# A change to a kernel

A Trainium2 kernel in raw Bass. Each change is traced through the code before it is run; then its result is given, and at the end why.

## The inputs

From the reference program:

~~~python
kernel_name = 'mk_gps_d2_gnn_r8_18c931'
~~~

The reference program's inputs, by name, type and shape:

~~~text
x: float32 [6250, 256]
src: int32 [100000]
dst: int32 [100000]
edge_weight: float32 [100000]
L0_gnn_W_l: float32 [256, 256]
L0_gnn_b_l: float32 [256]
L0_gnn_W_r: float32 [256, 256]
L0_gnn_b_r: float32 [256]
L0_gnn_att: float32 [8, 32]
L0_gnn_bias: float32 [256]
L0_mix_Wq: float32 [256, 256]
L0_mix_bq: float32 [256]
L0_mix_Wk: float32 [256, 256]
L0_mix_bk: float32 [256]
L0_mix_Wv: float32 [256, 256]
L0_mix_bv: float32 [256]
L0_mix_Wfc: float32 [256, 256]
L0_mix_bfc: float32 [256]
L0_ffn_Wg: float32 [256, 8]
L0_ffn_bg: float32 [8]
L0_ffn_W1: float32 [8, 256, 512]
L0_ffn_b1: float32 [8, 512]
L0_ffn_W2: float32 [8, 512, 256]
L0_ffn_b2: float32 [8, 256]
L1_gnn_W1: float32 [256, 64]
L1_gnn_b1: float32 [64]
L1_gnn_W2: float32 [64, 256]
L1_gnn_b2: float32 [256]
L1_mix_w_qkv: float32 [256, 768]
L1_mix_b_qkv: float32 [768]
L1_mix_kln_g: float32 [32]
L1_mix_kln_b: float32 [32]
L1_mix_vln_g: float32 [32]
L1_mix_vln_b: float32 [32]
L1_mix_w1: float32 [256, 256]
L1_mix_b1: float32 [256]
L1_mix_w2: float32 [256, 256]
L1_mix_b2: float32 [256]
L1_ffn_gate_w: float32 [256, 8]
L1_ffn_gate_b: float32 [8]
L1_ffn_w1: float32 [8, 256, 1024]
L1_ffn_b1: float32 [8, 1024]
L1_ffn_w2: float32 [8, 1024, 256]
L1_ffn_b2: float32 [8, 256]
~~~

## The kernel

This version passes the check below. Parts that the changes do not touch are left out, as marked.

~~~python
from contextlib import ExitStack
import numpy as np
import concourse.bass as bass
from concourse import mybir
ALU = mybir.AluOpType
ACT = mybir.ActivationFunctionType
AX = mybir.AxisListType
F32 = mybir.dt.float32
# ... lines 9 to 14 stand in the diff
E = 100000
H = 8
# ... lines 17 to 19 left out
LAST = N - (NB - 1) * P
NP = NB * P
NT = (E + P - 1) // P
EP = NT * P
GS = 8
BANKS = 8
NG = (NT + NB - 1 + GS - 1) // GS
NG += NG % 2
NS = NG * GS
SJ = (NS + P - 1) // P
TJ = (NT + P - 1) // P
TG = (NT + GS - 1) // GS
RING = 96
SPAD = SJ * P
LW = D + H
AW = D + H + 2
CH = P // H
CS = NS // CH
CL = CS * P
MASKED = -1.0e30
# ... lines 40 to 42 left out
MH = 64
# ... lines 44 to 54 left out
TW = D + 2
assert NS % CH == 0 and LAST < P and NB % 7 == 0
assert GS == 8 and RING % GS == 0 and 2 * NB * NE <= NS and 2 * NB * MH + RING * MH <= 2 * CL and TG == 2 * NB and NG > TG
class Chain:
    def __init__(self, eng, sem):
        self.eng, self.sem, self.base, self.n, self.first = eng, sem, 0, 0, 0
    def did(self, ins):
        ins.then_inc(self.sem, 1)
        self.n += 1
    def sync(self):
        self.eng.wait_ge(self.sem, self.base + self.n)
    def begin(self, per):
        self.first, self.per, self.n = self.base + self.n, per, 0
    def at(self, k):
        self.base, self.n = self.first + k * self.per, 0
# ... lines 70 to 83 stand in the diff
    for k in range(first * unroll):
        emit(k)
    if last > first:
        with eng.Fori(first, last) as i:
            for j in range(unroll):
                for lag, work, _ in stages:
                    work(i * unroll + (j - lag), (j - lag) % unroll, i + (j - lag) // unroll)
    for k in range(last * unroll, count + most):
        emit(k)
# ... lines 93 to 96 left out
def end_stage(nc, m):
    nc.clear_and_free_semaphores(m.live)
    m.live.clear()
    nc.all_engine_barrier()
def edge_steps(nc, m, a):
    with ExitStack() as ctx:
        def sb(name, shape, dt=F32):
            return ctx.enter_context(nc.sbuf_tensor("es_" + name, shape, dt))
        def ps(name):
            return ctx.enter_context(nc.psum_tensor("es_" + name, [P, 512], F32))
        pads = sb("pads", [1, 2, EP - E], I32)
        padw = sb("padw", [1, EP - E])
        ends = sb("ends", [1, 2, NT], I32)
        endb = sb("endb", [1, 2, NT], I32)
        endf = sb("endf", [1, 2, NT])
        zero = m.big0[0:1, 5 * SPAD + 2 * NT:5 * SPAD + 3 * NT]
        inc = m.big0[0:1, 5 * SPAD + 3 * NT:5 * SPAD + 4 * NT]
        row = sb("row", [1, 2, NT])
        ones = sb("ones", [1, P])
# ... lines 116 to 121 stand in the diff
        qsel = sb("qsel", [P, SJ])
        breal = sb("breal", [P, SJ])
# ... lines 124 to 135 left out
        fd = m.big0[:, 2 * SPAD:3 * SPAD].rearrange("p (j e) -> p j e", e=P)
        fl = m.big0[:, 3 * SPAD:4 * SPAD].rearrange("p (j e) -> p j e", e=P)
        flb = m.flb
        bank = [ps(f"bank{i}") for i in range(4)]
        copied, padset = m.sem("es_copied"), m.sem("es_padset")
        padded, endsin, planned = m.sem("es_padded"), m.sem("es_endsin"), m.sem("es_planned")
        spread, spreadback, ioted = m.sem("es_spread"), m.sem("es_spreadback"), m.sem("es_ioted")
        rowsin, floats = m.sem("es_rowsin"), m.sem("es_floats")
        m.rowed = nc.alloc_semaphore(name="rowed")
        m.stored, m.keyed = nc.alloc_semaphore(name="stored"), nc.alloc_semaphore(name="keyed")
# ... lines 146 to 152 stand in the diff
        x = m.big1[:, 0:NB * D].rearrange("p (b d) -> p b d", d=D)
        xpad, xin = m.sem("es_xpad"), m.sem("es_xin")
        with nc.Block(no_gpsimd_drain=True) as block:
            @block.sync
            def _(sp):
                tiles = a["dst"][0:(NT - 1) * P].rearrange("(t e) -> e t", e=P)
                sp.dma_start(ends[:, 0, 0:NT - 1], tiles[0:1, :], allow_slow_non_contiguous=True).then_inc(endsin, 16)
                sp.dma_start(ends[:, 1, 0:NT - 1], tiles[P - 1:P, :], allow_slow_non_contiguous=True).then_inc(endsin, 16)
                sp.dma_start(ends[:, 0, NT - 1:NT], a["dst"][(NT - 1) * P:(NT - 1) * P + 1].rearrange("(a n) -> a n", a=1)).then_inc(endsin, 16)
# ... lines 162 to 169 left out
                sp.wait_ge(padded, 48)
                sp.dma_start(ts[:, 0:TJ - 1, :], m.src_p[0:(TJ - 1) * P * P].rearrange("(j p e) -> p j e", p=P, e=P)).then_inc(tilesin, 16)
# ... lines 172 to 179 stand in the diff
                sp.dma_start(m.stab_d.rearrange("(j p) -> p j", p=P), sint[:, :], allow_slow_non_contiguous=True).then_inc(stored, 16)
                sp.wait_ge(planned, 5)
# ... lines 182 to 187 stand in the diff
                for q in range(4):
# ... lines 189 to 193 left out
            def _(pool):
                nc.gpsimd.memset(m.ident[:, :], 0.0).then_inc(identset, 1)
                pool.wait_ge(identset, 1)
# ... lines 197 to 207 left out
                for j in range(SJ):
                    at = bass.IndirectOffsetOnAxis(ap=tidx[:, j:j + 1], axis=0)
# ... lines 210 to 215 stand in the diff
                nc.vector.memset(tsf[:, TJ - 1, :], 0.0).then_inc(tilesf, 1)
                nc.vector.memset(x[:, NB - 1, :], 0.0).then_inc(xpad, 1)
                c.did(nc.vector.memset(ends[:, 1, NT - 1:NT], N))
# ... lines 219 to 222 left out
                c.did(nc.vector.memset(ones[:, :], 1.0))
# ... lines 224 to 322 left out
            def _(pe):
# ... lines 324 to 333 left out
                for q in range(8):
                    rows = (fs, fl, rw, tsf)[q // 2]
# ... lines 336 to 374 left out
def projection_weights(nc, m, ctx):
    def sb(name, shape):
        return ctx.enter_context(nc.sbuf_tensor("pn_" + name, shape, F32))
# ... lines 378 to 390 left out
def project_nodes(nc, m, a):
    with ExitStack() as ctx:
        def sb(name, shape, dt=F32):
            return ctx.enter_context(nc.sbuf_tensor("pn_" + name, shape, dt))
        x = m.big1[:, 0:NB * D].rearrange("p (b d) -> p b d", d=D)
        xr = m.big0[:, 0:NB * LW].rearrange("p (b d) -> p b d", d=LW)
# ... lines 397 to 401 left out
        attl = sb("attl", [P, KC, H])
# ... lines 403 to 414 stand in the diff
            @block.sync
            def _(sp):
                sp.wait_ge(m.stored, 64)
                sp.dma_start(m.btab, m.btab_d[0:NS].rearrange("(a n) -> a n", a=1)).then_inc(m.stored, 16)
                sp.dma_start(m.stab, m.stab_d[0:NS].rearrange("(a n) -> a n", a=1)).then_inc(m.stored, 16)
                sp.dma_start(m.ptab, m.ptab_d[0:NS].rearrange("(a n) -> a n", a=1)).then_inc(m.stored, 16)
                ends_of_groups = m.need_d[0:NS].rearrange("(g k) -> k g", k=GS)[GS - 1:GS, :]
# ... lines 422 to 430 left out
                pipeline(sp, NB, 2, (0, store_xt), (0, store_xl))
                for u in range(2):
                    sp.wait_ge(xt_stored[u], 16 * ((NB + 1 - u) // 2))
# ... lines 434 to 439 stand in the diff
                pool.wait_ge(s["masked"], 1)
# ... lines 441 to 445 left out
            @block.vector
# ... lines 447 to 453 stand in the diff
                                                  ALU.mult, ALU.mult))
                    for w in range(2):
                        c.did(nc.vector.tensor_scalar(bwide[:, w, q, :], m.iota[:, :], 0.0, bcol[:, w, q:q + 1],
# ... lines 457 to 462 stand in the diff
                        c.did(nc.vector.tensor_copy(wt[:, q, D:LW], bank[w][:, H * q:H * q + H]))
                    c.did(nc.vector.tensor_copy(bt[:, D:LW], bank[w][:, H * KC:H * KC + H]))
                c.sync()
                nc.vector.memset(m.tmp0[:, 0:1], 0.0).then_inc(s["foldedback"], 1)
# ... lines 467 to 472 stand in the diff
                    xk = x[:, k, :] if isinstance(k, int) else x[:, bass.ds(k, 1), :].rearrange("p a d -> p (a d)")
                    nc.vector.tensor_scalar(xn[:, u, 0:D], xk, m.mean[:, bass.ds(k, 1)], m.rstd[:, bass.ds(k, 1)],
                                            ALU.subtract, ALU.mult).then_inc(s["xn_ready"], 1)
                def evacuate(k, u, r):
# ... lines 477 to 479 left out
                    nc.vector.tensor_tensor(xls[:, u, :], xl_ps[u][:, 0:LW], bl[:, :], ALU.add).then_inc(s["xl_back"], 1)
                    dve.wait_ge(s["xr_made"], k + 1)
# ... lines 482 to 487 stand in the diff
                ins.then_inc(s["consts"], 1)
            @block.scalar
            def _(act):
                finish_stats(None, act, 1, nc, m, st, None, s["var"], s["std"])
                def evacuate(k, u, r):
                    act.wait_ge(s["xt_made"], k + 1)
                    if at_least(k, 2):
                        act.wait_ge(s["xr_made"], k - 1)
# ... lines 496 to 501 stand in the diff
                for w, wt in enumerate((wlt, wrt)):
# ... lines 503 to 511 left out
                def turn(k, u, r):
# ... lines 513 to 527 left out
                def gram(k, u, r):
                    rows = LAST if isinstance(k, int) and k == NB - 1 else P
                    first, final = isinstance(k, int) and k == 0, isinstance(k, int) and k == NB - 1
# ... lines 531 to 533 left out
                    last.then_inc(s["gram_made"], 1)
                pe.wait_ge(s["onesset"], 1)
                pipeline(pe, NB, 2, (0, turn), (0, gram), (1, project))
def score_edges(nc, m, a):
    with ExitStack() as ctx:
        def sb(name, shape, dt=F32):
            return ctx.enter_context(nc.sbuf_tensor("se_" + name, shape, dt))
        def ps(name, shape, dt=F32):
# ... lines 542 to 548 stand in the diff
        z = sb("z", [P, 2, GS, LW])
        w = sb("w", [P, 2, 2, D])
        attb = sb("attb", [P, D])
        ZB = 3
# ... lines 553 to 562 stand in the diff
            def _(pool):
                nc.gpsimd.iota(place[:, :], [[0, 1]], base=0, channel_multiplier=1,
                               allow_small_or_imprecise_dtypes=True).then_inc(s["placed"], 1)
                for h in range(2 * NG):
                    u, r = h % 4, h // 4
                    if h >= 4:
                        pool.wait_ge(landed[u], 16 * HS * r)
                        pool.wait_ge(s["z_ready"], 2 * h - 6)
# ... lines 571 to 593 left out
            def _(dve):
                dve.wait_ge(s["att_in"], 16)
                nc.vector.tensor_scalar(scaled[:, 0:D], attb[:, :], 1 - SLOPE, None, ALU.mult).then_inc(s["att_scaled"], 1)
# ... lines 597 to 609 left out
                def weigh(q, n, i):
# ... lines 611 to 613 left out
                    if at_least(q, 2):
                        dve.wait_ge(s["totalled"], q - 1)
                    nc.vector.scalar_tensor_tensor(w[:, v % 2, :, :], z[:, u, k:k + 2, 0:D], 0.0, wide,
                                                   ALU.max, ALU.mult).then_inc(s["weighed"], 1)
                def total(q, n, i):
                    v = n % (2 * GP)
                    dve.wait_ge(s["weighed"], q + 1)
                    nc.vector.tensor_reduce(m.ex[:, bass.ds(q * 2 * H, 2 * H)],
                                            w[:, v % 2, :, :].rearrange("p k (h c) -> p (k h) c", h=H), AX.X, ALU.add)\
                        .then_inc(s["totalled"], 1)
                def scores(q, n, i):
                    v, r = n % (2 * GP), ZB * i + n // (2 * GP)
                    if v % GP != GP - 1:
                        return
                    u, g = v // GP, 2 * r + v // GP
# ... lines 629 to 635 stand in the diff
                act.wait_ge(s["placed"], 1)
                def spread(g, u, r):
                    act.wait_ge(locals_in[u], 16 * (r + 1))
                    if at_least(g, 2):
                        act.wait_ge(s["z_made"], GP * (g - 1))
                    row = oht[:, u, :, :].rearrange("p k n -> p (k n)")
                    nc.scalar.activation(row, dlb[:, u, :], ACT.Abs, bias=place[:, 0:1], scale=-1.0).then_inc(s["oh_apart"], 1)
                    act.wait_ge(s["oh_apart"], g + 1)
                    nc.scalar.activation(row, row, ACT.Relu, bias=m.ones[:, 0:1], scale=-1.0).then_inc(s["oht_ready"], 1)
# ... lines 645 to 656 left out
            def _(pe):
                blocks = []
                def expand(q, n, j):
# ... lines 660 to 662 left out
                    pe.wait_ge(s["oht_ready"], g + 1)
                    if at_least(q, ZB):
                        pe.wait_ge(s["z_ready"], q - (ZB - 1))
                    if v % 2 == 0:
                        blocks[:] = blocks_of(nc, m, mybir.EngineType.PE, q * 2, 4)
                    for i in range(2):
                        last = nc.tensor.matmul(z_ps[n % ZB][:, i, 0:LW], oht[:, u, k + i, :], of_block(m.xr, blocks[2 * (v % 2) + i]),
                                                start=True, stop=True)
                    last.then_inc(s["z_made"], 1)
                pipeline(pe, NS // 2, ZB * 2 * GP, (0, expand))
def normalise_edges(nc, m, a):
# ... lines 674 to 686 stand in the diff
        bfc, t1, extra = sb("bfc", [P, D]), sb("t1", [P, KC, D]), sb("extra", [P, D])
        fold = [ctx.enter_context(nc.psum_tensor(f"ne_fold{i}", [P, 512], F32)) for i in range(4)]
# ... lines 689 to 695 stand in the diff
        assert CS % 4 == 0
        with nc.Block() as block:
            @block.gpsimd
            def _(pool):
                nc.gpsimd.memset(blank[:, :, 0:RW - 1], 0.0).then_inc(s["blank"], 1)
                nc.gpsimd.memset(blank[:, :, RW - 1:RW], 1.0e6).then_inc(s["blank"], 1)
# ... lines 702 to 723 left out
            def _(sp):
# ... lines 725 to 731 left out
                sp.wait_ge(s["blank"], 2)
                slots = m.buf1_d.rearrange("(q p b) d -> q p b d", p=P, b=16)
                for q in range(NE * CT // 16):
                    sp.dma_start(slots[q], blank[:, :, :].to_broadcast([P, 16, RW])).then_inc(s["blanked"], 16)
                for e in range(2):
                    sp.dma_start(m.y0_d[e * NP + N:(e + 1) * NP, :], blank[0:NP - N, 0, 0:D]).then_inc(s["blanked"], 16)
                sp.wait_ge(s["blanked"], NE * CT + 32)
            @block.vector
# ... lines 740 to 824 stand in the diff
                act.wait_ge(s["sums_made"], 1)
# ... lines 826 to 842 left out
            def _(pe):
# ... lines 844 to 863 left out
                def fold_out():
# ... lines 865 to 873 left out
                                             start=(h == 0), stop=(h == KC - 1))
# ... lines 875 to 895 stand in the diff
                    pe.wait_ge(s["exped"], min(4, (512 * (q + 1) * 4 - 1) // CL + 1))
                    for i in range(4):
                        j = 4 * q + i
                        last = nc.tensor.transpose(bank[q % 4][:, i * P:(i + 1) * P], al[:, j * P:(j + 1) * P], m.ident[:, :])
                    last.then_inc(s["unturned"], 1)
def aggregate_edges(nc, m, a):
    with ExitStack() as ctx:
        def sb(name, shape, dt=F32):
            return ctx.enter_context(nc.sbuf_tensor("ae_" + name, shape, dt))
# ... lines 905 to 908 left out
        sums = ctx.enter_context(nc.psum_tensor("ae_sums", [P, BANKS, 512], F32))
# ... lines 910 to 915 left out
        def exps(g):
            return m.ex[:, bass.ds(g * GS * H, GS * H)].rearrange("p (k h) -> p k h", h=H)
        with nc.Block() as block:
# ... lines 919 to 948 left out
                    nc.gpsimd.tensor_tensor(x, x, exps(g).unsqueeze(3).to_broadcast([P, GS, H, HC]), ALU.mult).then_inc(s["scaled"], 1)
                pipeline(pool, NG, U, (0, scale))
            @block.vector
            def _(dve):
# ... lines 953 to 955 left out
                for k in range(NB):
                    if k % 7 == 0:
                        ends = last_steps(nc, m, mybir.EngineType.DVE, k, 7)
                    done = sums[:, k % BANKS, 0:AW]
# ... lines 960 to 971 left out
            def _(pe):
# ... lines 973 to 978 left out
                def total(g, w, r):
# ... lines 980 to 1001 left out
def expert_loads0(m, a):
    part = lambda c: slice(c * P, (c + 1) * P)
    first = [(m.w1_0[:, c, e * F0:(e + 1) * F0], a["L0_ffn_W1"][e, part(c), :]) for c in range(KC) for e in range(NE)]
    second = [(m.w2_0[c][:, e * D:(e + 1) * D], a["L0_ffn_W2"][e, part(c), :]) for c in range(F0 // P) for e in range(NE)]
    return first + second
def attend_and_route0(nc, m, a):
    with ExitStack() as ctx:
        def sb(name, shape, dt=F32):
            return ctx.enter_context(nc.sbuf_tensor("ar_" + name, shape, dt))
# ... lines 1011 to 1017 left out
        best, least, sf = sb("best", [P, G]), sb("least", [P, G]), sb("sf", [P, 2, G])
# ... lines 1019 to 1021 left out
        token, tri, blank = sb("token", [P, NB]), sb("tri", [P, P]), sb("blank", [P, TW])
        tiles, tint, ends = sb("tiles", [P, NE]), sb("tint", [P, NE], I32), sb("ends", [1, NE], I32)
        base, step = sb("base", [P, NE + 1]), sb("step", [P, NE + 1])
        spare = m.big0[:, (KC + 1) * NE * F0:(KC + 1) * NE * F0 + (NE + 1) * T0]
        reached = spare.rearrange("p (e j) -> p e j", e=NE + 1)
        rows = best
        xs = [xs3[:, u, :] for u in range(3)] + [m.b2_0[:, u, :] for u in range(4)]
        xm = [xm3[:, u, :] for u in range(3)] + [m.b2_0[:, 4 + u, :] for u in range(4)]
        bank = [ctx.enter_context(nc.psum_tensor(f"ar_bank{i}", [P, 512], F32)) for i in range(8)]
# ... lines 1031 to 1316 left out
def experts0(nc, m, a):
    with ExitStack() as ctx:
        def sb(name, shape, dt=F32):
            return ctx.enter_context(nc.sbuf_tensor("e0_" + name, shape, dt))
# ... lines 1321 to 1324 left out
        which, idx = sb("which", [P, T0, 2]), sb("idx", [P, T0, 2], U32)
        ht, y = sb("ht", [P, 2, FC, UN]), sb("y", [P, 2, 2, D])
        bank = [ctx.enter_context(nc.psum_tensor(f"e0_bank{i}", [P, 512], F32)) for i in range(8)]
# ... lines 1328 to 1437 left out
def combine_and_project(nc, m, a):
    with ExitStack() as ctx:
        def sb(name, shape, dt=F32):
            return ctx.enter_context(nc.sbuf_tensor("cp_" + name, shape, dt))
# ... lines 1442 to 1446 left out
        bank = [ctx.enter_context(nc.psum_tensor(f"cp_bank{i}", [P, 512], F32)) for i in range(6)]
# ... lines 1448 to 1555 left out
def convolve(nc, m, a, which):
    with ExitStack() as ctx:
        def sb(name, shape, dt=F32):
            return ctx.enter_context(nc.sbuf_tensor(f"v{which}_" + name, shape, dt))
        NR = NG // 2
        rows = m.big0[:, 2 * NB * MH:2 * NB * MH + RING * MH].rearrange("p (r n) -> p r n", n=MH)
        oh = sb("oh", [P, 2, GS, P])
        xt = sb("xt", [P, D])
        bank = [ctx.enter_context(nc.psum_tensor(f"v{which}_bank{i}", [P, 512], F32)) for i in range(8)]
# ... lines 1565 to 1722 left out
                            V.tensor_tensor(part(m.agg, c), part(m.agg, c), dinv(c), ALU.mult).then_inc(s["scaled"], 1)
# ... lines 1724 to 1861 left out
def finish_and_route1(nc, m, a):
    with ExitStack() as ctx:
        def sb(name, shape, dt=F32):
            return ctx.enter_context(nc.sbuf_tensor("fr_" + name, shape, dt))
# ... lines 1866 to 1871 left out
        best, least, sf = sb("best", [P, G]), sb("least", [P, G]), sb("sf", [P, G])
# ... lines 1873 to 1876 left out
        bank = [ctx.enter_context(nc.psum_tensor(f"fr_bank{i}", [P, 512], F32)) for i in range(8)]
# ... lines 1878 to 1889 left out
        with nc.Block(no_gpsimd_drain=True) as block:
# ... lines 1891 to 2050 left out
            def _(act):
# ... lines 2052 to 2054 left out
                def turned(k):
# ... lines 2056 to 2089 left out
            def _(pe):
                def turn(k):
# ... lines 2092 to 2148 left out
def experts1(nc, m, a):
    with ExitStack() as ctx:
        def sb(name, shape, dt=F32):
            return ctx.enter_context(nc.sbuf_tensor("e1_" + name, shape, dt))
        FC, UT = F1 // P, CT // 2
# ... lines 2154 to 2163 left out
        consts, bad = sb("consts", [P, 3]), sb("bad", [P, 3, UT, D], mybir.dt.uint8)
        bank = [ctx.enter_context(nc.psum_tensor(f"e1_bank{i}", [P, 512], F32)) for i in range(8)]
# ... lines 2166 to 2170 left out
        with nc.Block(no_gpsimd_drain=True) as block:
# ... lines 2172 to 2201 left out
            def _(dve):
                V = nc.vector
                def turned(j, v, r):
# ... lines 2205 to 2254 left out
            def _(pe):
                def turn(j, v, r):
# ... lines 2257 to 2287 left out
def memory(nc, ctx):
    m = Chip()
    def sb(name, shape, dt=F32):
        return ctx.enter_context(nc.sbuf_tensor(name, shape, dt))
# ... lines 2292 to 2294 left out
    def sem(name):
        m.live.append(nc.alloc_semaphore(name=name))
        return m.live[-1]
    m.sem = sem
    m.src_p, m.dst_p, m.w_p = dram("src_p", [EP], I32), dram("dst_p", [EP], I32), dram("w_p", [EP])
    m.btab_d, m.key_d = dram("btab_d", [SPAD], I32), dram("key_d", [SPAD, P])
    m.dlr_d = dram("dlr_d", [SPAD, P], BF16)
    m.xnt_d, m.xl_d = dram("xnt_d", [NB, P, D]), dram("xl_d", [NB, P, LW])
    m.ident, m.iota, m.ones = sb("ident", [P, P]), sb("iota", [P, P]), sb("ones", [P, P])
    tabs = sb("tabs", [4, NS], I32)
    m.btab, m.stab, m.need, m.ptab = tabs[0:1, :], tabs[1:2, :], tabs[2:3, 0:NG], tabs[3:4, :]
    m.last = sb("last", [1, NB], I32)
# ... lines 2307 to 2319 left out
    m.ex = sb("ex", [P, NS * H])
# ... lines 2321 to 2327 left out
    m.big0, m.big1 = sb("big0", [P, 2 * CL]), sb("big1", [P, 2 * CL + 8])
# ... lines 2329 to 2331 left out
def build(nc, a, out):
    with ExitStack() as ctx:
        m = memory(nc, ctx)
        m.out = out
        with ExitStack() as proj:
            projection_weights(nc, m, proj)
# ... lines 2338 to 2350 stand in the diff
            attend_and_route0(nc, m, a)
            experts0(nc, m, a)
        combine_and_project(nc, m, a)
        end_stage(nc, m)
        for which in range(2):
            convolve(nc, m, a, which)
            end_stage(nc, m)
# ... lines 2358 to 2362 left out
    for name, turned in TURNED.items():
# ... lines 2364 to 2377 left out
~~~

## The check

Each version is built for the chip and then run in the instruction-level simulator with its race detector on. The run must end, and the outputs must be finite and agree with the reference within bounds. A version can fail by a data race, a semaphore race, a deadlock, NaN or inf, wrong values, a read of memory that it has not written, or a refusal by the build. The simulator fills memory that was never written with NaN and refuses most reads of bytes that still belong to an earlier tile.

## Change 1, to the kernel above

~~~diff
--- before.py
+++ after.py
@@ -9,6 +9,7 @@
 BF16 = mybir.dt.bfloat16
 I32 = mybir.dt.int32
 U32 = mybir.dt.uint32
+U8 = mybir.dt.uint8
 P = 128
 N = 6250
 D = 256
@@ -70,14 +71,16 @@
     def end(self, steps):
         assert self.n == self.per, (self.n, self.per)
         self.base, self.n = self.first + steps * self.per, 0
-def pipeline(eng, count, unroll, *stages):
+def pipeline(eng, count, unroll, *stages, head=0, within=None):
     stages = [(stage + (count,))[0:3] for stage in stages]
     most = max(lag for lag, _, _ in stages)
     def emit(k):
         for lag, work, n in stages:
             if 0 <= k - lag < n:
                 work(k - lag, (k - lag) % unroll, (k - lag) // unroll)
-    first = -(-most // unroll) + 1
+        if within is not None and k < head * unroll:
+            within(k)
+    first = max(-(-most // unroll) + 1, head)
     last = min(n for _, _, n in stages) // unroll
     if last - first < 2:
         first = last = 0
@@ -116,6 +119,8 @@
         bc = m.big0[:, 5 * SPAD:5 * SPAD + 2 * NT].rearrange("p (a t) -> p a t", a=2)
         tio = m.ex[:, 0:NT]
         junk = m.ex[:, NT:2 * NT]
+        inside = m.ex[:, 2 * NT:2 * NT + SPAD].rearrange("p (j e) -> p j e", e=P)
+        runs = m.ex[:, 2 * NT + SPAD:2 * NT + 2 * SPAD].rearrange("p (j e) -> p j e", e=P)
         sval = sb("sval", [P, SJ])
         cnt = sb("cnt", [P, SJ])
         tsel = sb("tsel", [P, SJ])
@@ -146,7 +151,7 @@
         m.weighted = nc.alloc_semaphore(name="weighted")
         stored = m.stored
         turned, turnedback, chain = m.sem("es_turned"), m.sem("es_turnedback"), m.sem("es_chain")
-        identset = m.sem("es_identset")
+        identset, told = m.sem("es_identset"), m.sem("es_told")
         tilesin, tilesf = m.sem("es_tilesin"), m.sem("es_tilesf")
         reached, reachback = m.sem("es_reached"), m.sem("es_reachback")
         ndst = NT // 2
@@ -172,8 +177,6 @@
                 sp.dma_start(ts[0:NT - (TJ - 1) * P, TJ - 1, :], m.src_p[(TJ - 1) * P * P:EP].rearrange("(p e) -> p e", e=P)).then_inc(tilesin, 16)
                 sp.wait_ge(planned, 2)
                 sp.dma_start(m.btab_d.rearrange("(j p) -> p j", p=P), bint[:, :], allow_slow_non_contiguous=True).then_inc(stored, 16)
-                sp.wait_ge(floats, 1)
-                sp.dma_start(m.key_d.rearrange("(j p) e -> p j e", p=P), fd[:, :, :]).then_inc(m.keyed, 16)
                 sp.wait_ge(planned, 3)
                 sp.dma_start(m.ptab_d.rearrange("(j p) -> p j", p=P), pint[:, :], allow_slow_non_contiguous=True).then_inc(stored, 16)
                 sp.wait_ge(planned, 4)
@@ -182,6 +185,8 @@
                 sp.dma_start(m.need_d.rearrange("(j p) -> p j", p=P), nint[:, :], allow_slow_non_contiguous=True).then_inc(stored, 16)
                 sp.wait_ge(floats, 4)
                 sp.dma_start(m.dlr_d.rearrange("(j p) e -> p j e", p=P), flb[:, :, :]).then_inc(m.rowed, 16)
+                sp.wait_ge(told, 4)
+                sp.dma_start(m.key_d.rearrange("(j p) e -> p j e", p=P), runs[:, :, :]).then_inc(m.keyed, 16)
             @block.scalar
             def _(act):
                 act.wait_ge(xpad, 1)
@@ -210,6 +215,14 @@
                     for rows, table in ((rs, m.src_p), (rd, m.dst_p), (rw, m.w_p)):
                         nc.gpsimd.indirect_dma_start(rows[:, j, :], None, table.rearrange("(t e) -> t e", e=P), at)\
                             .then_inc(rowsin, 16)
+                pool.wait_ge(floats, 3)
+                nc.gpsimd.tensor_scalar(inside[:, :, :], fl[:, :, :], 0.0, float(P - 1), ALU.max, ALU.min).then_inc(told, 1)
+                pool.wait_ge(told, 1)
+                nc.gpsimd.tensor_tensor(runs[:, :, :], fl[:, :, :], inside[:, :, :], ALU.subtract).then_inc(told, 1)
+                pool.wait_ge(told, 2)
+                nc.gpsimd.tensor_scalar(runs[:, :, :], runs[:, :, :], 8192.0, None, ALU.mult).then_inc(told, 1)
+                pool.wait_ge(told, 3)
+                nc.gpsimd.tensor_tensor(runs[:, :, :], runs[:, :, :], fd[:, :, :], ALU.add).then_inc(told, 1)
             @block.vector
             def _(dve):
                 c = Chain(dve, chain)
@@ -403,12 +416,13 @@
         xn = sb("xn", [P, 2, D + 1])
         xt = sb("xt", [P, 2, D])
         xls = sb("xls", [P, 2, LW])
+        small, empty = sb("small", [P, NS]), sb("empty", [P, NS])
         bank = [ctx.enter_context(nc.psum_tensor(f"pn_bank{i}", [P, 512], F32)) for i in range(8)]
         xt_ps, xl_ps, xr_ps, gram_ps = bank[0:2], bank[2:4], bank[4:6], bank[6:8]
         m.live += [m.stored, m.keyed, m.weighted, m.rowed]
         names = ("masked attset folded foldedback var std "
                  "xn_ready xn_free xt_made xt_ready xt_bank xt_used xtst0 xtst1 xl_made xr_made xl_back xr_back "
-                 "xlst0 xlst1 gram_made onesset chain consts").split()
+                 "xlst0 xlst1 gram_made onesset chain consts w ln").split()
         s = {n: m.sem("pn_" + n) for n in names}
         xt_stored, xl_stored = [s["xtst0"], s["xtst1"]], [s["xlst0"], s["xlst1"]]
         with nc.Block() as block:
@@ -434,6 +448,7 @@
                     sp.wait_ge(xl_stored[u], 16 * ((NB + 1 - u) // 2))
                 sp.wait_ge(m.stored, 128)
                 sp.wait_ge(m.rowed, 16)
+                sp.wait_ge(m.keyed, 16)
             @block.gpsimd
             def _(pool):
                 nc.gpsimd.memset(attm[:, :, :], 1.0).then_inc(s["masked"], 1)
@@ -447,7 +462,6 @@
             def _(dve):
                 c = Chain(dve, s["chain"])
                 dve.wait_ge(m.weighted, 16 * 9)
-                dve.wait_ge(m.keyed, 16)
                 dve.wait_ge(s["masked"], 3)
                 for q in range(KC):
                     c.did(nc.vector.tensor_scalar(attl[:, q, :], attm[:, q, :], attc[:, q:q + 1], SLOPE,
@@ -457,6 +471,9 @@
                                                       ALU.mult, ALU.add))
                 c.sync()
                 nc.vector.memset(m.ones[:, :], 1.0).then_inc(s["attset"], 1)
+                lw = m.w[:, 0:NS]
+                c.did(nc.vector.tensor_scalar(small[:, :], lw, 2.0 ** -60, None, ALU.is_lt))
+                c.did(nc.vector.tensor_scalar(empty[:, :], lw, 0.0, MASKED, ALU.is_le, ALU.mult))
                 dve.wait_ge(s["folded"], 1)
                 for w, (wt, bt) in enumerate(((wl, bl), (wr, br))):
                     for q in range(KC):
@@ -467,6 +484,13 @@
                 dve.wait_ge(s["foldedback"], 1)
                 finish_stats(dve, None, 0, nc, m, st, c, s["var"], s["std"])
                 nc.vector.memset(xn[:, :, D:D + 1], 1.0).then_inc(s["onesset"], 1)
+                scaled = m.ex[:, 0:NS]
+                c.did(nc.vector.tensor_scalar(scaled, small[:, :], 2.0 ** 60, 1.0, ALU.mult, ALU.add))
+                c.sync()
+                c.did(nc.vector.tensor_tensor(lw, scaled, lw, ALU.mult))
+                c.sync()
+                nc.vector.tensor_scalar(lw, lw, 2.0 ** -63, None, ALU.max).then_inc(s["w"], 1)
+                c.did(nc.vector.scalar_tensor_tensor(empty[:, :], small[:, :], -60.0 * float(np.log(2.0)), empty[:, :], ALU.mult, ALU.add))
                 def normalise(k, u, r):
                     if at_least(k, 2):
                         dve.wait_ge(s["gram_made"], k - 1)
@@ -482,6 +506,9 @@
                     nc.vector.tensor_tensor(xr[:, bass.ds(k, 1), :].rearrange("p a d -> p (a d)"), xr_ps[u][:, 0:LW], br[:, :],
                                             ALU.add).then_inc(s["xr_back"], 1)
                 pipeline(dve, NB, 2, (0, normalise), (2, evacuate))
+                dve.wait_ge(s["ln"], 1)
+                c.sync()
+                c.did(nc.vector.tensor_tensor(lw, empty[:, :], lw, ALU.add))
                 dve.wait_ge(s["gram_made"], NB)
                 for q in range(KC):
                     ins = nc.vector.tensor_copy(m.gram[:, q, :], gram_ps[q][:, 0:D + 1])
@@ -496,6 +523,8 @@
                         act.wait_ge(xt_stored[u], 16 * r)
                     nc.scalar.copy(xt[:, u, :], xt_ps[u][:, 0:D]).then_inc(s["xt_ready"], 1)
                 pipeline(act, NB, 2, (0, evacuate))
+                act.wait_ge(s["w"], 1)
+                nc.scalar.activation(m.w[:, 0:NS], m.w[:, 0:NS], ACT.Ln).then_inc(s["ln"], 1)
             @block.tensor
             def _(pe):
                 pe.wait_ge(s["attset"], 1)
@@ -542,7 +571,7 @@
             return ctx.enter_context(nc.psum_tensor("se_" + name, shape, dt))
         GP = GS // 2
         HS = GS // 2
-        xj = m.big1[:, CL:CL + 2 * GS * LW].rearrange("p (u k d) -> p u k d", u=2, k=GS)
+        xj = m.big1[:, P + CL:P + CL + 2 * GS * LW].rearrange("p (u k d) -> p u k d", u=2, k=GS)
         half_of = lambda u: xj[:, u // 2, (u % 2) * HS:(u % 2 + 1) * HS, :]
         dlb, place = sb("dlb", [P, 2, GS * P], BF16), sb("place", [P, 1])
         oht = sb("oht", [P, 2, GS, P])
@@ -553,10 +582,10 @@
         z_ps = [ps(f"z_ps{i}", [P, 2, 512]) for i in range(ZB)]
         scaled = ps("scaled", [P, 512])
         s = {n: m.sem("se_" + n) for n in
-             "xj0 xj1 xj2 xj3 st0 st1 st2 st3 att_in att_scaled dl0 dl1 placed oh_apart oht_ready z_made z_ready weighed totalled al_ready keys".split()}
+             "xj0 xj1 xj2 xj3 st0 st1 st2 st3 att_in att_scaled dl0 dl1 placed oh_apart oht_ready z_made z_ready weighed totalled al_ready keys matched".split()}
         locals_in = [s["dl0"], s["dl1"]]
         landed, stored = [s[f"xj{u}"] for u in range(4)], [s[f"st{u}"] for u in range(4)]
-        key = m.big1[:, 0:CL]
+        key = m.big1[:, P:P + CL]
         table = m.xl_d.rearrange("b p d -> (b p) d")
         with nc.Block() as block:
             @block.gpsimd
@@ -629,7 +658,34 @@
                     dve.wait_ge(s["totalled"], q + 1)
                     ex = m.ex[:, bass.ds(g * GS * H, GS * H)].rearrange("p (k h) -> p k h", h=H)
                     nc.vector.tensor_tensor(ex, ex, z[:, u, :, D:LW], ALU.add).then_inc(s["al_ready"], 1)
-                pipeline(dve, NS // 2, ZB * 2 * GP, (0, add), (1, weigh), (2, total), (3, scores))
+                pieces, head = CL // 512, 7
+                def mark_runs(q):
+                    k = q - (head * ZB * 2 * GP - 3 * pieces)
+                    if k < 0:
+                        return
+                    kind, o = k // pieces, k % pieces * 512
+                    if k == 0:
+                        dve.wait_ge(s["keys"], 16 * CH)
+                        nc.vector.tensor_copy(m.ends[:, 0:1], key[:, 0:1]).then_inc(s["matched"], 1)
+                        nc.vector.tensor_copy(m.ends[:, 1:2], key[:, CL - 1:CL]).then_inc(s["matched"], 1)
+                    if kind == 0:
+                        n = min(512, CL - 1 - o)
+                        nc.vector.tensor_tensor(m.run[:, o + 1:o + 1 + n], key[:, o + 1:o + 1 + n], key[:, o:o + n],
+                                                ALU.is_equal).then_inc(s["matched"], 1)
+                    elif kind == 1:
+                        if k == pieces:
+                            dve.wait_ge(s["matched"], pieces + 2)
+                        nc.vector.tensor_scalar(m.first[:, o:o + 512], key[:, o:o + 512], m.ends[:, 0:1], None, ALU.is_equal).then_inc(s["matched"], 1)
+                        if k == pieces:
+                            nc.vector.memset(m.run[:, 0:1], 1.0).then_inc(s["matched"], 1)
+                            nc.vector.memset(m.run[:, CL:CL + 1], 1.0).then_inc(s["matched"], 1)
+                    else:
+                        dve.wait_ge(s["matched"], k + 4)
+                        n = 512 if o + 512 < CL else 513
+                        nc.vector.tensor_scalar(m.run[:, o:o + n], m.run[:, o:o + n], -1.0, -MASKED, ALU.add, ALU.mult)
+                        nc.vector.tensor_scalar(m.final[:, o:o + 512], key[:, o:o + 512], m.ends[:, 1:2], None, ALU.is_equal).then_inc(s["matched"], 1)
+                assert CL % 512 == 0
+                pipeline(dve, NS // 2, ZB * 2 * GP, (0, add), (1, weigh), (2, total), (3, scores), head=head, within=mark_runs)
             @block.scalar
             def _(act):
                 act.dma_start(attb[:, :], a["L0_gnn_att"].rearrange("h c -> (h c)").partition_broadcast(P)).then_inc(s["att_in"], 16)
@@ -674,13 +730,11 @@
     with ExitStack() as ctx:
         def sb(name, shape, dt=F32):
             return ctx.enter_context(nc.sbuf_tensor("ne_" + name, shape, dt))
-        small, lnw, empty = sb("small", [P, NS]), sb("lnw", [P, NS]), sb("empty", [P, NS])
-        cols = sb("cols", [P, 4])
-        cki, carry = sb("cki", [P, 1]), sb("carry", [P, 2])
-        rows = sb("rows", [1, 6, P])
+        cols, carry, fix = sb("cols", [P, 4]), sb("carry", [P, 2]), sb("fix", [P, 4])
+        rows = sb("rows", [1, 6, 2, P])
         bank = [ctx.enter_context(nc.psum_tensor(f"ne_bank{i}", [P, 512], F32)) for i in range(4)]
         blank = sb("blank", [P, 1, RW])
-        s = {n: m.sem("ne_" + n) for n in "blank blanked w ln logw turned back cols rowps rows colps exps exped unturned done chain".split()}
+        s = {n: m.sem("ne_" + n) for n in "blank blanked logw turned back cols rowps rows colps exps exped unturned done chain".split()}
         wfct, wq, wkt, wvt = (sb(n, [P, KC, D]) for n in ("wfct", "wq", "wkt", "wvt"))
         bq, bqw = sb("bq", [P, KC]), sb("bqw", [P, KC, P])
         bkv, sums, nbk = sb("bkv", [1, 2, D]), sb("sums", [1, 2, D]), sb("nbk", [1, D])
@@ -689,7 +743,6 @@
         s.update({n: m.sem("ne_" + n) for n in ("weights masked wide nbk sums_made sums_back sums_ready a_made a_back kv_made kv_back kv_ready "
                                                 "t1_made t1_back m0_made m0_back bias_ready").split()})
         bd = m.bd
-        key, run = m.big1[:, 0:CL], m.big1[:, CL:2 * CL + 1]
         al, top = m.big0[:, 0:CL], m.big0[:, CL:2 * CL]
         exv = m.ex[:, :].rearrange("p (c j h) -> p c j h", c=CH, h=H)
         NQ4 = CS // 4
@@ -740,85 +793,75 @@
             def _(dve):
                 c = Chain(dve, s["chain"])
                 V = nc.vector
-                w = m.w[:, 0:NS]
-                c.did(V.tensor_scalar(small[:, :], w, 2.0 ** -60, None, ALU.is_lt))
-                c.did(V.tensor_scalar(empty[:, :], w, 0.0, MASKED, ALU.is_le, ALU.mult))
-                c.sync()
-                c.did(V.tensor_scalar(lnw[:, :], small[:, :], 2.0 ** 60, 1.0, ALU.mult, ALU.add))
-                c.sync()
-                c.did(V.tensor_tensor(lnw[:, :], lnw[:, :], w, ALU.mult))
-                c.sync()
-                V.tensor_scalar(lnw[:, :], lnw[:, :], 2.0 ** -63, None, ALU.max).then_inc(s["w"], 1)
-                c.did(V.memset(run[:, 0:1], 0.0))
-                c.did(V.memset(run[:, CL:CL + 1], 0.0))
-                c.did(V.tensor_tensor(run[:, 1:CL], key[:, 1:CL], key[:, 0:CL - 1], ALU.is_equal))
-                c.sync()
-                c.did(V.tensor_scalar(run[:, 1:CL], run[:, 1:CL], -1.0, -MASKED, ALU.add, ALU.mult))
-                dve.wait_ge(s["ln"], 1)
-                c.did(V.scalar_tensor_tensor(lnw[:, :], small[:, :], -60.0 * float(np.log(2.0)), lnw[:, :], ALU.mult, ALU.add))
-                c.sync()
-                c.did(V.tensor_tensor(lnw[:, :], lnw[:, :], empty[:, :], ALU.add))
-                c.sync()
-                V.tensor_tensor(top.rearrange("p (j c h) -> p c j h", c=CH, h=H), exv,
-                                lnw[:, :].rearrange("p (c j) -> p c j", c=CH).unsqueeze(3).to_broadcast([P, CH, CS, H]),
-                                ALU.add).then_inc(s["logw"], 1)
+                for i in range(4):
+                    o = slice(i * CS // 4, (i + 1) * CS // 4)
+                    V.tensor_tensor(top.rearrange("p (j c h) -> p c j h", c=CH, h=H)[:, :, o, :], exv[:, :, o, :],
+                                    m.w[:, 0:NS].rearrange("p (c j) -> p c j", c=CH)[:, :, o].unsqueeze(3)
+                                    .to_broadcast([P, CH, CS // 4, H]), ALU.add).then_inc(s["logw"], 1)
+                c.did(V.tensor_copy(cols[:, 1:3], m.ends[:, :]))
                 for q in range(NQ4):
                     dve.wait_ge(s["turned"], q + 1)
                     V.tensor_copy(al[:, q * 512:(q + 1) * 512], bank[q % 4][:, :]).then_inc(s["back"], 1)
                 dve.wait_ge(s["back"], NQ4)
-                dve.wait_ge(s["turned"], NQ4)
-                c.sync()
-                def scan(out, forward, initial):
-                    if forward:
-                        c.did(V.tensor_tensor_scan(out, run[:, 0:CL], al, initial, ALU.add, ALU.max))
-                    else:
-                        c.did(V.tensor_tensor_scan(out[:, ::-1], run[:, 1:CL + 1][:, ::-1], top[:, ::-1], initial, ALU.add, ALU.max))
-                    c.sync()
-                c.did(V.tensor_copy(cols[:, 1:2], key[:, 0:1]))
-                c.did(V.tensor_copy(cols[:, 2:3], key[:, CL - 1:CL]))
-                c.sync()
-                for turn, (out, forward) in enumerate(((top, True), (key, False))):
-                    scan(out, forward, MASKED)
-                    V.tensor_copy(cols[:, 0:1], out[:, CL - 1:CL] if forward else out[:, 0:1]).then_inc(s["cols"], 1)
-                    dve.wait_ge(s["rowps"], turn + 1)
-                    for i in range(3):
+                c.did(V.tensor_tensor_scan(top, m.run[:, 0:CL], al, MASKED, ALU.add, ALU.max))
+                c.sync()
+                c.did(V.tensor_tensor_scan(top[:, ::-1], m.run[:, 1:CL + 1][:, ::-1], top[:, ::-1], MASKED, ALU.add, ALU.max))
+                c.sync()
+                c.did(V.tensor_copy(cols[:, 0:1], top[:, CL - 1:CL]))
+                c.did(V.tensor_copy(cols[:, 3:4], top[:, 0:1]))
+                c.sync()
+                V.tensor_tensor(fix[:, 0:1], cols[:, 1:2], cols[:, 2:3], ALU.is_equal).then_inc(s["cols"], 1)
+                c.did(V.tensor_tensor(al, al, top, ALU.subtract))
+                dve.wait_ge(s["rowps"], 1)
+                value, near, far, fresh, through, best = (rows[:, i, :, :] for i in range(6))
+                hc = lambda r: r.rearrange("a t (h c) -> a t h c", h=H)
+                for out, (ahead, behind) in ((value, (0, 3)), (near, (1, 2)), (far, (2, 1))):
+                    for t, i in enumerate((ahead, behind)):
                         v = bank[0][0:1, i * P:(i + 1) * P].rearrange("a (c h) -> a h c", h=H)
-                        c.did(V.tensor_copy(rows[:, i, :].rearrange("a (h c) -> a h c", h=H), v if forward else v[:, :, ::-1]))
-                    c.sync()
-                    far, near = (rows[:, 2, :], rows[:, 1, :]) if forward else (rows[:, 1, :], rows[:, 2, :])
-                    hc = lambda r: r.rearrange("a (h c) -> a h c", h=H)
-                    c.did(V.memset(rows[:, 3, :], 0.0))
-                    c.sync()
-                    c.did(V.tensor_tensor(hc(rows[:, 3, :])[:, :, 1:CH], hc(near)[:, :, 1:CH], hc(far)[:, :, 0:CH - 1], ALU.is_equal))
-                    c.did(V.tensor_tensor(rows[:, 4, :], near, far, ALU.is_equal))
-                    c.sync()
-                    c.did(V.tensor_tensor(rows[:, 4, :], rows[:, 4, :], rows[:, 3, :], ALU.mult))
-                    c.sync()
-                    c.did(V.tensor_scalar(rows[:, 3:5, :], rows[:, 3:5, :], -1.0, -MASKED, ALU.add, ALU.mult))
-                    c.sync()
-                    c.did(V.tensor_tensor_scan(rows[:, 5, :], rows[:, 4, :], rows[:, 0, :], MASKED, ALU.add, ALU.max))
-                    c.did(V.memset(rows[:, 1, :], MASKED))
-                    c.sync()
-                    c.did(V.tensor_tensor(hc(rows[:, 1, :])[:, :, 1:CH], hc(rows[:, 5, :])[:, :, 0:CH - 1],
-                                          hc(rows[:, 3, :])[:, :, 1:CH], ALU.add))
-                    c.sync()
-                    v = rows[:, 2, :].rearrange("a (c h) -> a h c", h=H)
-                    V.tensor_copy(v if forward else v[:, :, ::-1], hc(rows[:, 1, :])).then_inc(s["rows"], 1)
-                    dve.wait_ge(s["colps"], turn + 1)
-                    c.did(V.tensor_copy(carry[:, turn:turn + 1], bank[1][:, 0:1]))
-                    c.sync()
-                    scan(out, forward, carry[:, turn:turn + 1])
+                        c.did(V.tensor_copy(hc(out)[:, t, :, :], v if t == 0 else v[:, :, ::-1]))
+                c.did(V.memset(fresh, 0.0))
+                c.sync()
+                c.did(V.tensor_tensor(hc(fresh)[:, :, :, 1:CH], hc(near)[:, :, :, 1:CH], hc(far)[:, :, :, 0:CH - 1], ALU.is_equal))
+                c.did(V.tensor_tensor(through, near, far, ALU.is_equal))
+                c.sync()
+                c.did(V.tensor_tensor(through, through, fresh, ALU.mult))
+                c.sync()
+                c.did(V.tensor_scalar(rows[:, 3:5, :, :], rows[:, 3:5, :, :], -1.0, -MASKED, ALU.add, ALU.mult))
+                c.sync()
+                c.did(V.tensor_tensor_scan(best.rearrange("a t c -> a (t c)"), through.rearrange("a t c -> a (t c)"),
+                                           value.rearrange("a t c -> a (t c)"), MASKED, ALU.add, ALU.max))
+                c.did(V.memset(near, MASKED))
+                c.sync()
+                c.did(V.tensor_tensor(hc(near)[:, :, :, 1:CH], hc(best)[:, :, :, 0:CH - 1], hc(fresh)[:, :, :, 1:CH], ALU.add))
+                c.sync()
+                for t in range(2):
+                    v = far[:, t, :].rearrange("a (c h) -> a h c", h=H)
+                    V.tensor_copy(v if t == 0 else v[:, :, ::-1], hc(near)[:, t, :, :]).then_inc(s["rows"], 1)
+                dve.wait_ge(s["colps"], 1)
+                c.did(V.tensor_copy(carry[:, :], bank[1][:, 0:2]))
+                c.sync()
+                c.did(V.tensor_tensor(fix[:, 1:2], cols[:, 3:4], carry[:, 0:1], ALU.subtract))
+                c.did(V.tensor_tensor(fix[:, 2:3], cols[:, 0:1], carry[:, 1:2], ALU.subtract))
+                c.sync()
+                c.did(V.tensor_scalar(fix[:, 1:3], fix[:, 1:3], 0.0, None, ALU.min))
+                c.sync()
+                c.did(V.tensor_tensor(fix[:, 3:4], fix[:, 1:2], fix[:, 2:3], ALU.max))
+                c.sync()
+                c.did(V.tensor_tensor(fix[:, 3:4], fix[:, 3:4], fix[:, 0:1], ALU.mult))
+                c.sync()
+                c.did(V.tensor_tensor(fix[:, 2:3], fix[:, 2:3], fix[:, 3:4], ALU.subtract))
+                c.sync()
                 for q in range(4):
                     o = slice(q * CL // 4, (q + 1) * CL // 4)
-                    V.tensor_tensor(al[:, o], al[:, o], key[:, o], ALU.subtract).then_inc(s["exps"], 1)
+                    c.did(V.scalar_tensor_tensor(al[:, o], m.first[:, o], fix[:, 1:2], al[:, o], ALU.mult, ALU.add))
+                    c.sync()
+                    V.scalar_tensor_tensor(al[:, o], m.final[:, o], fix[:, 2:3], al[:, o], ALU.mult, ALU.add).then_inc(s["exps"], 1)
                 for q in range(NQ4):
                     dve.wait_ge(s["unturned"], q + 1)
                     V.tensor_copy(exv[:, :, 4 * q:4 * q + 4, :].rearrange("p c j h -> p j c h"),
                                   bank[q % 4][:, :].rearrange("p (j c h) -> p j c h", j=4, h=H)).then_inc(s["done"], 1)
             @block.scalar
             def _(act):
-                act.wait_ge(s["w"], 1)
-                nc.scalar.activation(lnw[:, :], lnw[:, :], ACT.Ln).then_inc(s["ln"], 1)
                 act.wait_ge(s["weights"], 16 * 9)
                 for q in range(KC):
                     nc.scalar.activation(bqw[:, q, :], m.iota[:, :], ACT.Identity, bias=bq[:, q:q + 1], scale=0.0).then_inc(s["wide"], 1)
@@ -875,21 +918,22 @@
                     for h in range(KC):
                         last = nc.tensor.matmul(fold[1][:, 0:D], bqw[:, h, :], t1[:, h, :], start=(h == 0), stop=(h == KC - 1))
                     last.then_inc(s["m0_made"], 1)
-                pe.wait_ge(s["logw"], 1)
                 for q in range(NQ4):
+                    pe.wait_ge(s["logw"], min(4, (16 * q + 15) // CS + 1))
                     if q >= 4:
                         pe.wait_ge(s["back"], q - 3)
                     for i in range(4):
                         last = nc.tensor.transpose(bank[q % 4][:, i * P:(i + 1) * P], top[:, (4 * q + i) * P:(4 * q + i + 1) * P], m.ident[:, :])
                     last.then_inc(s["turned"], 1)
                 fold_out()
-                for turn in range(2):
-                    pe.wait_ge(s["cols"], turn + 1)
-                    for i in range(3):
-                        last = nc.tensor.matmul(bank[0][0:1, i * P:(i + 1) * P], cols[:, i:i + 1], m.ident[:, :], start=True, stop=True)
-                    last.then_inc(s["rowps"], 1)
-                    pe.wait_ge(s["rows"], turn + 1)
-                    nc.tensor.matmul(bank[1][:, 0:1], rows[:, 2, :], m.ones[0:1, 0:1], start=True, stop=True).then_inc(s["colps"], 1)
+                pe.wait_ge(s["cols"], 1)
+                for i in range(4):
+                    last = nc.tensor.matmul(bank[0][0:1, i * P:(i + 1) * P], cols[:, i:i + 1], m.ident[:, :], start=True, stop=True)
+                last.then_inc(s["rowps"], 1)
+                pe.wait_ge(s["rows"], 2)
+                for t in range(2):
+                    last = nc.tensor.matmul(bank[1][:, t:t + 1], rows[:, 2, t, :], m.ones[0:1, 0:1], start=True, stop=True)
+                last.then_inc(s["colps"], 1)
                 for q in range(NQ4):
                     if q >= 4:
                         pe.wait_ge(s["done"], q - 3)
@@ -2338,13 +2382,19 @@
             edge_steps(nc, m, a)
             project_nodes(nc, m, a)
             end_stage(nc, m)
-        score_edges(nc, m, a)
-        end_stage(nc, m)
         with ExitStack() as ffn:
             m.m0 = ffn.enter_context(nc.sbuf_tensor("mixing", [P, KC, D], F32))
             m.fbias = ffn.enter_context(nc.sbuf_tensor("mixing_bias", [P, D], F32))
-            normalise_edges(nc, m, a)
-            end_stage(nc, m)
+            with ExitStack() as marks:
+                m.run = marks.enter_context(nc.sbuf_tensor("run", [P, CL + 8], BF16))
+                m.ends = marks.enter_context(nc.sbuf_tensor("ends_of_rows", [P, 2], F32))
+                spare = P + CL + 2 * GS * LW
+                m.first = m.big1[:, spare:spare + CL // 4].bitcast(U8)
+                m.final = m.big1[:, 0:CL // 4].bitcast(U8)
+                score_edges(nc, m, a)
+                end_stage(nc, m)
+                normalise_edges(nc, m, a)
+                end_stage(nc, m)
             aggregate_edges(nc, m, a)
             end_stage(nc, m)
             expert_weights0(nc, m, ffn)
~~~

### Trace

1. Hunks in order.
 - `U8` is added. `pipeline` gains `head` and `within`.
 - edge_steps: `inside` and `runs` in `m.ex`, semaphore `told`, four pool operations; the `key_d` DMA moves last and reads `runs`.
 - project_nodes: `small`, `empty`, semaphores `w` and `ln`; `m.w` becomes its logarithm in place, with `m.ex[:, 0:NS]` as scratch; the `keyed` wait moves from DVE to SP.
 - score_edges: `key` and `xj` shift by P; `mark_runs` fills `m.run`, `m.first`, `m.final`, `m.ends` under `matched`.
 - normalise_edges: four `logw` pieces, two scans instead of four, one carry exchange for both directions, `fix`; matching PE waits.
 - build: `run` and `ends_of_rows` are allocated around the two stages; mixing tensors are allocated earlier.

2. Constants: NT=782, NB=49, NG=104, NS=832, SJ=7, SPAD=896, CS=52, CL=6656, LW=264, NQ4=13. `m.ex` has 6656 words. `inside` is words 1564..2459, `runs` 2460..3355, and `tio` and `junk` end at 1564. Other residents of `m.ex` would be in left-out lines 124-135, which cannot be checked.

3. Are the pool operations ordered? GpSimd does not order its cores between instructions, but each step waits `told` 1, 2, 3. SP waits `told` 4 before its DMA. The `floats` producers are left out; the passing code used `floats` 1 for `fd` and 4 for `flb`, so 3 for `fl` is consistent but not visible. SP cannot leave the block before `told` 4, so the pool's reads of `fd` and `fl` end before project_nodes reuses big0. The DMA still reading `runs` meets only scratch words 0..831 there, and SP waits `m.keyed` 16 before the stage ends.

4. What does the key mean? key = fd + 8192*(fl - clamp(fl, 0, 127)). In-block edges keep the node id; out-of-block copies go to at least 8192 or below zero. A tile repeated for two blocks therefore cannot show the same real id twice apart in one row, which `first` and `final` need. Distinct out-of-block ids in one step stay distinct even after rounding, because they differ by about 8193 or more.

5. Log weights on DVE: `small` and `empty` read `lw`; `c.sync()` stands before `foldedback`. Then `scaled`, sync, product into `lw`, sync, max with inc `w`. ACT waits `w` 1, runs Ln and increments `ln`; DVE waits `ln` 1 and `c.sync()` before adding `empty`. ACT reaches Ln after its own pipeline, which does not need `ln`, so no cycle. Zero weight: 0 becomes 2^-63, Ln is finite, plus -60 ln 2 plus MASKED, as before. Both sources exist before the block.

6. Does anyone need the raw `m.w` afterwards? The old code kept it and wrote `lnw`. Printed later stages read `m.w` only in normalise_edges. aggregate_edges and convolve bodies are largely left out; a raw read there would give wrong values. No printed line shows one, so this stays a residual risk.

7. `pipeline`: unroll 24, count 416, most 3. first = max(2, 7) = 7, last = 17. `emit` covers k=0..167 and calls `within` there; the loop covers 168..407 and the tail 408..418 fails `k < 168`. mark_runs has k = q-129, so 0..38, exactly 3*13 calls, none inside `Fori`. The other engines' trip splits do not alter semaphore totals.

8. `matched`: k=0 adds two copies and one compare, 3; after k=12 it is 15, and k=13 waits pieces+2 = 15. k=13 adds one plus two memsets, 18; after k=25, 30. k=26 waits k+4 = 30; each later call waits the previous `final`. k=38 waits 42 and reaches 43. No wait is ambiguous, since DVE waits for the full total issued.
 `keys` is waited at 16*CH, but its DMAs are in left-out lines; if they were issued only after a loop that needs DVE progress, q=129 would stall. Nothing printed says so.

9. Overlap in big1: `key` words 128..6783, `xj` 6784..11007, `first` 11008..12671 of 13320, `final` 0..1663. Does `final` eat unread keys? Piece p writes words 128p..128p+127 and reads from 128+512p. p=0 writes 0..127 and reads 128..639; p=1 writes 128..255, which piece 0 read, and waits for piece 0; p=12 writes 1536..1663 and reads 6272..6783. All compares of kinds 0 and 1 finished by the wait of 30. The last key column was saved in `m.ends` at k=0. The sliding overlap is sound.

10. `run`: last compare n=511 writes 6145..6655; memsets fill 0 and 6656; the last kind-2 piece takes n=513, through 6656, within CL+8. 1 becomes 0 and 0 becomes -1e30, which BF16 holds. uint8 flags are plain 0/1 and every operand starts at partition 0.

11. normalise: piece i of `logw` covers j = 13i..13i+12; transpose group q needs j up to 4q+3. `(16q+15)//52 + 1` gives 1 at q=0, 2 at q=3 (j=15), 4 at q=12. Removing the separate `turned` wait is harmless: the copy loop already waits 13, so the scan may overwrite `top`.

12. Scans: forward writes `top`, sync, backward in place at equal addresses, sync; `top` is the segment maximum inside each row. `cols` 0 and 3 are synced before the instruction that increments `cols`. PE writes four disjoint 128-column pieces of bank 0, whose last copy was covered by `back` 13. Each uses start=True without accumulation, which the Trainium skill's PSUM page allows for disjoint columns. DVE reads after `rowps` 1. `fix[:, 0:1]` is outside the chain, but `rowps` follows `cols`, so its later read is ordered.

13. Carry: t=0 takes (value 0, near 1, far 2), t=1 takes (3, 2, 1) reversed. `fresh` is zero at c=0, so the flattened scan resets at each head and direction. `rows` reaches 2 before both column matmuls into bank 1; `colps` 1 precedes the copy. Bank 1 is rewritten only after `exps`, which follows.

14. Are the corrections right? fix1 = min(first max - carry, 0), fix2 likewise. If the row is one run, fix2 - max(fix1, fix2) makes the sum min(fix1, fix2); otherwise the flags do not meet. A MASKED carry gives +1e30, clipped to 0; an all-masked run beside a real carry gets -1e30 and exp gives 0. Every in-place step has `c.sync()`, including between the two updates of `al`. No NaN path appears, since 0 * -1e30 is 0.

15. Space: `run` adds 13,328 bytes per partition and two 3,328-byte tensors move; the full total cannot be formed from the print.

16. No printed line fails. The riskiest access is `final` over `key`, closed by `dve.wait_ge(s["matched"], k + 4)` and the P offset. The remaining doubts are unseen later reads of `m.w`, the issue place of the key loads, and space. A pass is the forecast.

Verdict before the run: it passes the check (chance of passing: 71 in 100).

### Result

The version passed the check. It also gave the right result on a Trainium2 chip.

## Why change 1 passed

A near version failed with a data race:

~~~text
RaceCondition: Single-core race (core 0)
WRITE(big1) without proper synchronization with prior op READ(big1) which is DVE instruction #864, but this WRITE is only synchronized with DVE instructions through #862.
Prior Instruction I-5395 : DVE TensorScalarPtr out=[dt.uint8@big1_set:[[53280, 128], [1, 512]]] in=[dt.float32@big1_set+128:[[13320, 128], [1, 512]], dt.float32@ends_of_rows_set+1:[[2, 128], [1, 1]]] op0=AluOpType.is_equal reverse0=False op1=AluOpType.bypass reverse1=False apply_transpose=False is_tensor_scalar_addr=False is_scalar_tensor_tensor=False is_tensor_tensor_scan=False negate_second_output=False 
[cut]
~~~

From that version to this one:

~~~diff
--- before.py
+++ after.py
@@ -676,14 +676,13 @@
                         if k == pieces:
                             dve.wait_ge(s["matched"], pieces + 2)
-                        nc.vector.tensor_scalar(m.first[:, o:o + 512], key[:, o:o + 512], m.ends[:, 0:1], None, ALU.is_equal)
+                        nc.vector.tensor_scalar(m.first[:, o:o + 512], key[:, o:o + 512], m.ends[:, 0:1], None, ALU.is_equal).then_inc(s["matched"], 1)
                         if k == pieces:
                             nc.vector.memset(m.run[:, 0:1], 1.0).then_inc(s["matched"], 1)
                             nc.vector.memset(m.run[:, CL:CL + 1], 1.0).then_inc(s["matched"], 1)
                     else:
-                        if k == 2 * pieces:
-                            dve.wait_ge(s["matched"], pieces + 4)
+                        dve.wait_ge(s["matched"], k + 4)
                         n = 512 if o + 512 < CL else 513
                         nc.vector.tensor_scalar(m.run[:, o:o + n], m.run[:, o:o + n], -1.0, -MASKED, ALU.add, ALU.mult)
-                        nc.vector.tensor_scalar(m.final[:, o:o + 512], key[:, o:o + 512], m.ends[:, 1:2], None, ALU.is_equal)
+                        nc.vector.tensor_scalar(m.final[:, o:o + 512], key[:, o:o + 512], m.ends[:, 1:2], None, ALU.is_equal).then_inc(s["matched"], 1)
                 assert CL % 512 == 0
                 pipeline(dve, NS // 2, ZB * 2 * GP, (0, add), (1, weigh), (2, total), (3, scores), head=head, within=mark_runs)
~~~

The tightest place is `m.final` laid over `key` in `mark_runs`. `m.final` takes words 0..1663 of `m.big1` as bytes, while `key` starts at word 128 (`P:P + CL`). Piece p writes words 128p..128p+127 and reads from word 128+512p, so piece 1 overwrites words 128..255, which piece 0 reads. Only the wait before each piece orders the two.

`dve.wait_ge(s["matched"], k + 4)` does it. The count is 15 after the compares, 18 after k=13 and 30 after k=25. Thus k=26 waits 30, k=27 waits 31 (piece 0 finished), and k=38 waits 42 and ends at 43.

In the `final` pieces the near version waited only at `k == 2 * pieces` for 17, and it put no increment on `m.first` or `m.final`. Its message names a read of 512 words at `big1_set+128` by an instruction writing 512 bytes at offset 0, which is piece 0. The writer is cut; likely it is piece 1.

The rule comes from the message: a DVE write must be synchronised with an earlier DVE read of the same bytes. The skill pages measure only read-after-write on one engine as unsafe without a semaphore, so whether the near version goes wrong on a chip is not shown.

In the kernel before the change, `key` had no byte flags over it.

The trace in hindsight. The forecast was right. Step 9 decided it, with step 8's count: the overlap of `final` and `key` was found, and the per-piece wait closes it. The semaphore values 3, 15, 18, 30, 42 and 43 and the word ranges recount as stated. 

Step 3 rested on left-out `floats` producers, step 6 on unseen later reads of `m.w`, step 8 on unseen key loads, and step 15 on a space total that cannot be formed. The result settles the build and its space, and that no stall or wrong value arises from those places on the tested inputs, in the simulator and on the chip.

To carry over. When a narrower result is laid over its own source in pieces on one engine, compute which earlier piece read the words each piece overwrites, and check that a completion wait covers that piece rather than only the start of the loop.
